# A change to a kernel

A Trainium2 kernel in Tile. Each change is traced through the code before it is run; then its result is given, and at the end why.

## The inputs

The reference program's inputs, by name, type and shape:

~~~text
L0_attn_x: float32 [16, 512, 128]
L0_attn_qkv_w: float32 [128, 128]
L0_attn_temp: float32 [16, 1]
L0_attn_out_w: float32 [128, 128]
L0_attn_out_b: float32 [128]
L0_ffn_W1: float32 [4, 128, 512]
L0_ffn_b1: float32 [4, 512]
L0_ffn_W2: float32 [4, 512, 128]
L0_ffn_b2: float32 [4, 128]
L0_ffn_Wg: float32 [128, 4]
L0_ffn_bg: float32 [4]
L1_attn_w_qkv: float32 [128, 384]
L1_attn_w_proj: float32 [128, 128]
L1_attn_b_proj: float32 [128]
L1_ffn_expert_sel: float32 [32, 128]
L1_ffn_keys: float32 [32, 128, 64]
L1_ffn_values: float32 [32, 64, 128]
~~~

## The kernel

This version passes the check below.

~~~python
from contextlib import ExitStack
import concourse.bass as bass
import concourse.tile as tile
from concourse import mybir
from concourse._compat import with_exitstack
from concourse.masks import make_identity
F32 = mybir.dt.float32
F32R = mybir.dt.float32r
BF16 = mybir.dt.bfloat16
I32 = mybir.dt.int32
AF = mybir.ActivationFunctionType
ALU = mybir.AluOpType
AX = mybir.AxisListType
PSUM = bass.MemoryType.PSUM
DRAM = bass.MemoryType.DRAM
P = 128
NB = 16
T = 4
N = T * P
H = 16
HD = 8
E0, NC0 = 4, 4
E1, NC1 = 32, 16
UE = P // E1
TOPK = 4
LN_EPS = 1e-5
SCALE = HD**-0.5
HR = 3 * HD
KS = 4 * HR
KM = KS + 8
NKZ = 4
VS = 16
BLK = 256
BT = BLK // P
GROUPS = (((0, 4), (4, 10), (10, 16)), ((0, 4), (4, 10), (10, 16)))
XG = 9
GM = max(b - a for k in GROUPS for a, b in k)
MAXBLK = GM * N // BLK + E0 - 1
RING = 5
AHEAD = 1
GATES = 4
STATS = 6
FILL = 1
LEAD_IN = 11
LEAD = 24
BANKS_GELU = {"p1": 3, "p2": 2, "acc": 1, "mi": 2}
BANKS = {"p1": 3, "p2": 3, "acc": 1, "mi": 1}
SHARED = {"pr0": "hs", "pr1": "hh", "onl": "rb", "stage": "hh", "rope": "hl"}
@with_exitstack
def macaron(ctx: ExitStack, tc: tile.TileContext, a: dict, out: bass.AP):
    nc = tc.nc
    vec, act, gps, sync = nc.vector, nc.scalar, nc.gpsimd, nc.sync
    const = ctx.enter_context(tc.tile_pool(name="const", bufs=1))
    work = ctx.enter_context(tc.tile_pool(name="work", bufs=1))
    dram = ctx.enter_context(tc.tile_pool(name="dram", bufs=1, space=DRAM))
    pools = {"work": work, "const": const}
    banks = {}
    def share_psum(**bufs):
        if banks:
            pools["psum_stack"].close()
        stack = pools["psum_stack"] = ctx.enter_context(ExitStack())
        pools["ps"] = stack.enter_context(tc.tile_pool(name="ps", bufs=1, space=PSUM, reuse_waits="tile"))
        banks.update(bufs)
    share_psum(**BANKS_GELU)
    def psum(tag, shape=(P, N), dtype=F32):
        return pools["ps"].tile(list(shape), dtype, tag=tag, name=tag, bufs=banks[tag])
    def sb(tag, shape=(P, N), dtype=F32, bufs=1, pool="work"):
        return pools[pool].tile(list(shape), dtype, tag=SHARED.get(tag, tag), name=tag, bufs=bufs)
    def bc(ap, shape):
        return ap.to_broadcast(list(shape))
    def mm(out_, lhsT, rhs, start, stop):
        nc.tensor.matmul(out_, lhsT=lhsT, rhs=rhs, start=start, stop=stop)
    def mm3(out_, w, xs, start=True, stop=True):
        mm(out_, w[1], xs[0], start, False)
        mm(out_, w[0], xs[1], False, False)
        mm(out_, w[0], xs[0], False, stop)
    x = []
    def load_x(b):
        xb = const.tile([P, T, P], F32, tag=f"x{b}", name=f"x{b}")
        sync.dma_start(out=xb, in_=a["x"][b].rearrange("(p t) d -> p t d", t=T))
        x.append(xb)
    def held(name, shape, src, dtype=F32, pool="const"):
        t = sb(name, shape, dtype, pool=pool)
        sync.dma_start(out=t, in_=src)
        return t
    def split(name, cols, src, pool="const"):
        parts = [sb(name + p, (P, cols), F32R, pool=pool) for p in "hl"]
        for c in range(0, cols, N):
            w = min(N, cols - c)
            st = sb("stage", bufs=RING)[:, :w]
            sync.dma_start(out=st, in_=src[:, c : c + w])
            hi, lo = (p[:, c : c + w] for p in parts)
            act.copy(hi, st)
            vec.tensor_tensor(lo, st, hi, ALU.subtract)
        return parts
    def swap_pool(old, new, side):
        if old:
            stacks[old].close()
        stacks[new] = ctx.enter_context(ExitStack())
        pools[new] = stacks[new].enter_context(
            tc.tile_pool(name=new, bufs=1, side=side, reuse_waits="tile")
        )
    stacks = {}
    swap_pool(None, "lanes", "left")
    swap_pool(None, "early", "right")
    for b in range(*GROUPS[0][0]):
        load_x(b)
    ident = const.tile([P, P], F32, tag="ident", name="ident")
    make_identity(nc, ident)
    identb = const.tile([P, P], BF16, tag="identb", name="identb")
    vec.tensor_copy(identb, ident)
    identr = const.tile([P, P], F32R, tag="identr", name="identr")
    vec.tensor_copy(identr, ident)
    mhalf = const.tile([P, T], F32, tag="mhalf", name="mhalf")
    gps.memset(mhalf, -0.5)
    wg = held("wg", (P, E0), a["wg"])
    bg = held("bg", (P, E0), a["bg"])
    rank = held("rank", (P, E0), a["rank"])
    below = held("below", (P, P), a["below"], BF16)
    ones = held("ones", (P, P), a["ones"], BF16)
    onesf = held("onesf", (P, T * NB), a["onesf"])
    starts = held("starts", (P, MAXBLK), a["starts"])
    b1 = held("b1", (P, NC0, E0), a["b1"])
    b2 = held("b2", (P, E0), a["b2"])
    b2h = const.tile([P, E0], F32, tag="b2h", name="b2h")
    vec.tensor_scalar(b2h, b2, 0.5, None, ALU.mult)
    zero = sb("yrow", (P, BLK), bufs=2, pool="early")
    vec.memset(zero, 0.0)
    nblk = lambda k, g: (GROUPS[k][g][1] - GROUPS[k][g][0]) * N // BLK + E0 - 1
    rows_in, rows_out = [], []
    for g in range(max(len(k) for k in GROUPS)):
        n = max(nblk(k, g) for k in range(2) if g < len(GROUPS[k]))
        rows_in.append(dram.tile([n * BLK, P], F32, tag=f"rin{g}", name=f"rin{g}"))
        rows_out.append(dram.tile([n * BLK, P], F32, tag=f"rout{g}", name=f"rout{g}"))
    def clear(g, lo, hi):
        sync.dma_start(
            out=rows_in[g][lo * BLK : hi * BLK, :].rearrange("(p r) d -> p r d", p=P),
            in_=bc(zero.rearrange("p (r d) -> p r d", d=P)[:, :1, :], (P, (hi - lo) * BLK // P, P)),
        )
    w1s = dram.tile([E0, P, 2, NC0 * P], F32, tag="w1s", name="w1s")
    def stash(e):
        st = sb("stage", bufs=RING)
        sync.dma_start(out=st, in_=a["w1"][e])
        hi = sb("hs", dtype=F32R, bufs=RING)
        act.copy(hi, st)
        lo = sb("hl", dtype=F32R, bufs=RING)
        vec.tensor_tensor(lo, st, hi, ALU.subtract)
        yield
        for i, part in enumerate((hi, lo)):
            sync.dma_start(out=w1s[e, :, i, :], in_=part.bitcast(F32))
    def normed(bs, who, where, eng=None):
        most, *small = {"s": (STATS, F32, 2, "lanes"), "g": (GATES, F32, 2, "early")}.get(who, (1, F32, 2))
        n = len(bs)
        st = sb(who + "st", (P, most, T, 6), *small)
        mv = sb(who + "mv", (P, most, T, 2), *small)
        for i, b in enumerate(bs):
            for t in range(T):
                vec.bn_stats(st[:, i, t, :], x[b][:, t, :])
                vec.bn_aggr(mv[:, i, t, :], st[:, i, t, :])
        rs = sb(who + "rs", (P, most, T), *small)
        vec.tensor_scalar(rs[:, :n, :], mv[:, :n, :, 1], LN_EPS, None, ALU.add)
        gps.tensor_tensor(rs[:, :n, :], rs[:, :n, :], bc(mhalf[:, None, :], (P, n, T)), ALU.pow)
        yield
        xns = []
        for i, b in enumerate(bs):
            tag, bufs, pool = where(i)
            xn = sb(tag, (P, T, P), bufs=bufs, pool=pool)
            for t in range(T):
                (eng or vec).tensor_scalar(
                    xn[:, t, :], x[b][:, t, :], mv[:, i, t, 0:1], rs[:, i, t : t + 1], ALU.subtract, ALU.mult
                )
            xns.append(xn)
        return xns
    def turned(xn, ring="mi"):
        tp = psum(ring, xn.shape)
        for t in range(xn.shape[1]):
            nc.tensor.transpose(tp[:, t, :], xn[:, t, :], ident)
        return tp.rearrange("p t d -> p (t d)")
    def halves(tp, tags, bufs=1, pool="work"):
        xh = sb(tags[0], tp.shape, F32R, bufs, pool)
        act.copy(xh, tp)
        xl = sb(tags[1], tp.shape, F32R, bufs, pool)
        vec.tensor_tensor(xl, tp, xh, ALU.subtract)
        return xh, xl
    def add_back(b, yt, ring="mi"):
        tp = psum(ring, (P, T, P))
        for t in range(T):
            nc.tensor.transpose(tp[:, t, :], yt[:, t * P : (t + 1) * P], ident)
        vec.tensor_tensor(x[b], tp, x[b], ALU.add)
    def abreast(gens):
        gens = list(gens)
        while gens:
            gens = [g for g in gens if next(g, StopIteration) is not StopIteration]
            yield
    def staggered(gens):
        gens, live = list(gens), []
        while gens or live:
            live += gens[:1]
            del gens[:1]
            live = [g for g in live if next(g, StopIteration) is not StopIteration]
            yield
    groups = {}
    rows = {}
    def gates(k, g, bs):
        lo, hi = GROUPS[k][g]
        if bs[0] == lo:
            groups[k, g] = {"oh": sb("oh", (P, T * GM, E0), BF16, bufs=4, pool="early")}
        oh = groups[k, g]["oh"]
        xns = yield from normed(bs, "g", lambda i: ("xg", XG, "early"))
        yield
        yield from abreast(gate(k, b, xn, oh[:, (b - lo) * T : (b - lo + 1) * T, :]) for b, xn in zip(bs, xns))
    def gate(k, b, xn, oh):
        rows[k, b] = xn
        xf = sb("xf", bufs=GATES, pool="early")
        act.copy(xf, turned(xn))
        yield
        lp = psum("mi", (P, T, E0))
        for t in range(T):
            mm(lp[:, t, :], xf[:, t * P : (t + 1) * P], wg, True, True)
        lg = sb("lg0", (P, T, E0), bufs=GATES, pool="early")
        vec.tensor_tensor(lg, lp, bc(bg[:, None, :], (P, T, E0)), ALU.add)
        yield
        mx = sb("mx0", (P, T), bufs=GATES, pool="early")
        vec.tensor_reduce(mx, lg, AX.X, ALU.max)
        eq = sb("eq0", (P, T, E0), bufs=GATES, pool="early")
        vec.tensor_tensor(eq, lg, bc(mx[:, :, None], (P, T, E0)), ALU.is_equal)
        rk = sb("rk0", (P, T, E0), bufs=GATES, pool="early")
        vec.tensor_tensor(rk, eq, bc(rank[:, None, :], (P, T, E0)), ALU.mult)
        mr = sb("mr0", (P, T), bufs=GATES, pool="early")
        vec.tensor_reduce(mr, rk, AX.X, ALU.max)
        vec.tensor_tensor(oh, rk, bc(mr[:, :, None], (P, T, E0)), ALU.is_equal)
    def place(k, g):
        lo, hi = GROUPS[k][g]
        n = (hi - lo) * T
        nb = nblk(k, g)
        oh = groups[k, g]["oh"][:, :n, :]
        flat = oh.rearrange("p n e -> p (n e)")
        cp = psum("mi", (P, 2, n, E0))
        mm(cp[:, 0, :, :].rearrange("p n e -> p (n e)"), ones, flat, True, True)
        mm(cp[:, 1, :, :].rearrange("p n e -> p (n e)"), below, flat, True, True)
        cnt = sb("cnt", (P, T * GM, E0), pool="early")[:, :n, :]
        vec.tensor_copy(cnt, cp[:, 0, :, :])
        off = sb("off", (P, T * GM, E0), pool="early")[:, :n, :]
        vec.tensor_tensor(off, cp[:, 1, :, :], cnt, ALU.subtract)
        cum = sb("cum", (P, E0, T * GM), pool="early")[:, :, :n]
        for e in range(E0):
            vec.tensor_tensor_scan(cum[:, e, :], onesf[:, :n], cnt[:, :, e], 0.0, ALU.mult, ALU.add)
        vec.tensor_tensor(off, off, cum.rearrange("p e n -> p n e"), ALU.add)
        al = sb("al", (P, E0), I32, pool="early")
        vec.tensor_scalar(al, cum[:, :, n - 1], float(BLK - 1), None, ALU.add)
        sh = BLK.bit_length() - 1
        vec.tensor_scalar(al, al, sh, sh, ALU.logical_shift_right, ALU.logical_shift_left)
        alf = sb("alf", (P, E0), pool="early")
        vec.tensor_copy(alf, al)
        st = sb("st", (P, E0), pool="early")
        vec.tensor_tensor_scan(st, onesf[:, :E0], alf, 0.0, ALU.mult, ALU.add)
        vec.tensor_tensor(st, st, alf, ALU.subtract)
        vec.tensor_tensor(off, off, bc(st[:, None, :], (P, n, E0)), ALU.add)
        vec.tensor_tensor(off, off, oh, ALU.mult)
        posf = sb("posf", (P, T * GM), pool="early")[:, :n]
        vec.tensor_reduce(posf, off, AX.X, ALU.add)
        pos = sb("pos", (P, T * GM), I32, bufs=4, pool="early")
        groups[k, g]["placed"] = vec.tensor_copy(pos[:, :n], posf)
        groups[k, g]["pos"] = pos
        ge = sb("ge", (P, MAXBLK, E0), pool="early")[:, :nb, :]
        vec.tensor_tensor(
            ge, bc(starts[:, :nb, None], (P, nb, E0)), bc(st[:, None, :], (P, nb, E0)), ALU.is_ge
        )
        ids = sb("ids", (P, MAXBLK), bufs=2, pool="early")
        vec.tensor_reduce(ids[:, :nb], ge, AX.X, ALU.add)
        idi = sb("idi", (P, MAXBLK), I32, bufs=4, pool="early")
        vec.tensor_scalar(idi[:, :nb], ids[:, :nb], -1.0, None, ALU.add)
        groups[k, g]["ids"] = idi
        vec.tensor_tensor(ge[:, :, : E0 - 1], ge[:, :, : E0 - 1], ge[:, :, 1:], ALU.subtract)
        bp = sb("bp", (P, MAXBLK, NC0 + 1, E0), pool="early")[:, :nb, :, :]
        for c in range(NC0):
            vec.tensor_tensor(bp[:, :, c, :], ge, bc(b1[:, None, c, :], (P, nb, E0)), ALU.mult)
        vec.tensor_tensor(bp[:, :, NC0, :], ge, bc(b2h[:, None, :], (P, nb, E0)), ALU.mult)
        bias = sb("bias", (P, MAXBLK, NC0 + 1), bufs=4, pool="early")
        vec.tensor_reduce(bias[:, :nb, :], bp, AX.X, ALU.add)
        groups[k, g]["bias"] = bias
    def scatter(k, g):
        lo, hi = GROUPS[k][g]
        pos = groups[k, g]["pos"]
        key = f"scatter{k}{g}"
        for b in range(lo, hi):
            for t in range(T):
                i = (b - lo) * T + t
                ins = gps.indirect_dma_start(
                    out=rows_in[g][:, :],
                    out_offset=bass.IndirectOffsetOnAxis(ap=pos[:, i : i + 1], axis=0),
                    in_=rows[k, b][:, t, :],
                    in_offset=None,
                ).ins
                if i:
                    tc.declare_no_dep(ins, group=key, reason="no two tokens have the same position")
                tc.add_to_no_dep_group(key, ins)
                yield
    def load_block(k, g, j):
        e = nc.values_load(
            groups[k, g]["ids"][0:1, j : j + 1],
            engines=[mybir.EngineType.SP],
            min_val=0,
            max_val=E0 - 1,
            skip_runtime_bounds_check_because="it counts which of the E0 experts start by then, less one",
        )
        xb = sb("xb", (P, BT, P), bufs=AHEAD + 1, pool="early")
        groups[k, g]["load"] = sync.dma_start(
            out=xb, in_=rows_in[g][j * BLK : (j + 1) * BLK, :].rearrange("(p t) d -> p t d", t=BT)
        )
        w1 = sb("bw1", (P, 2, NC0 * P), F32R, bufs=AHEAD + 1, pool="early")
        sync.dma_start(out=w1.bitcast(F32), in_=w1s[bass.ds(e, 1)].rearrange("o p k n -> p (o k) n"))
        w2 = sb("bw2", (P, NC0 * P), bufs=AHEAD + 1, pool="early")
        sync.dma_start(out=w2, in_=a["w2"][bass.ds(e, 1)].rearrange("o p n -> p (o n)"))
        return halves(turned(xb, "p2"), ("bxh", "bxl"), AHEAD + 1, "early"), (w1[:, 0, :], w1[:, 1, :]), w2
    def block(k, g, j, xs, w1, w2):
        bias = groups[k, g]["bias"]
        acc = psum("acc", (P, BLK))
        for c in range(NC0):
            hp = psum("p1", (P, BLK))
            mm3(hp, [m[:, c * P : (c + 1) * P] for m in w1], xs)
            hs = sb("hs", (P, BLK), bufs=RING)
            act.activation(hs, hp, AF.Gelu, bias=bias[:, j, c : c + 1])
            mm(acc, w2[:, c * P : (c + 1) * P], hs, c == 0, c == NC0 - 1)
        yt = sb("ysT", (P, BT, P), bufs=2, pool="early")
        act.activation(
            yt.rearrange("p t d -> p (t d)"), acc, AF.Identity, bias=bias[:, j, NC0 : NC0 + 1], scale=0.5
        )
        yr = sb("yrow", (P, BT, P), bufs=2, pool="early")
        vec.tensor_copy(yr, turned(yt, "p2").rearrange("p (t d) -> p t d", t=BT))
        sync.dma_start(out=rows_out[g][j * BLK : (j + 1) * BLK, :].rearrange("(p t) d -> p t d", t=BT), in_=yr)
    def blocks(k, g, due=()):
        n = nblk(k, g)
        due = list(due)
        for j in range(n + AHEAD):
            if len(due) <= j < n:
                due.append(load_block(k, g, j))
            if j >= AHEAD:
                block(k, g, j - AHEAD, *due.pop(0))
    def gather(k, g, b):
        pos = groups[k, g]["pos"]
        for t in range(T):
            i = (b - GROUPS[k][g][0]) * T + t
            gps.indirect_dma_start(
                out=x[b][:, t, :],
                out_offset=None,
                in_=rows_out[g][: nblk(k, g) * BLK, :],
                in_offset=bass.IndirectOffsetOnAxis(ap=pos[:, i : i + 1], axis=0),
                compute_op=ALU.add,
            )
    def stats(bs):
        xns = yield from normed(bs, "s", lambda i: lane_ring(i, 0))
        yield
        yield from abreast(stat(*c) for c in zip(bs, xns, range(STATS)))
    def lane_ring(lane, i):
        if lane < 2:
            return f"s{i}", 2, "work"
        if lane < 4:
            return ("hh", "hl")[lane - 2], RING, "work"
        return f"f{lane}{i}", 1, "lanes"
    def stat(b, xn, lane):
        def buf(tag, shape=(P, N), dtype=F32):
            if tag in ("s0", "s1", "s2", "s3", "s4"):
                ring, bufs, pool = lane_ring(lane, int(tag[1]))
                return sb(ring, shape, dtype, bufs, pool)
            return sb(tag, shape, dtype, STATS, "lanes")
        tp = turned(xn)
        xh = buf("s1", dtype=F32R)
        act.copy(xh, tp)
        xl = buf("s2", dtype=F32R)
        vec.tensor_tensor(xl, tp, xh, ALU.subtract)
        xs = (xh, xl)
        yield
        wp = psum("mi")
        mm3(wp, wtok, xs)
        wsq = buf("s4")
        ss = buf("ss", (P, 1))
        act.activation(wsq, wp, AF.Square, accum_out=ss)
        w = buf("s3")
        vec.tensor_copy(w, wp)
        yield
        rn = buf("rn", (P, 1))
        vec.tensor_scalar(rn, ss, 1e-24, None, ALU.max)
        vec.reciprocal(rn, rn)
        hn = buf("hn", (P, H))
        vec.tensor_scalar(hn, headt, rn, None, ALU.mult)
        yield
        sp = psum("mi", (P, T, H))
        for t in range(T):
            mm(sp[:, t, :], wsq[:, t * P : (t + 1) * P], hn, True, True)
        mx = buf("mxs", (P, T))
        vec.tensor_reduce(mx, sp, AX.X, ALU.max)
        ex = buf("exs", (P, T, H))
        vec.tensor_tensor(ex, sp, bc(mx[:, :, None], (P, T, H)), ALU.subtract)
        act.activation(ex, ex, AF.Exp)
        yield
        den = buf("dens", (P, T))
        vec.tensor_reduce(den, ex, AX.X, ALU.add)
        rden = buf("rdens", (P, T))
        vec.reciprocal(rden, den)
        pi = buf("pi", (P, T, H))
        vec.tensor_tensor(pi, ex, bc(rden[:, :, None], (P, T, H)), ALU.mult)
        pix = buf("s0", (P, T * H, HD))
        vec.tensor_copy(pix, bc(pi.rearrange("p t h -> p (t h)")[:, :, None], (P, T * H, HD)))
        yield
        tp = turned(pix.rearrange("p (t h) d -> p t (h d)", t=T))
        pit = buf("s2")
        spi = buf("spi", (P, 1))
        act.activation(pit, tp, AF.Copy, accum_out=spi)
        prod = buf("s1")
        dr = buf("dr", (P, 1))
        vec.scalar_tensor_tensor(prod, pit, 1.0, wsq, ALU.mult, ALU.mult, accum_out=dr)
        rp = buf("rp", (P, 1))
        vec.tensor_scalar(rp, spi, 1e-8, None, ALU.add)
        vec.reciprocal(rp, rp)
        at = buf("at", (P, 1))
        vec.tensor_scalar(at, dr, rp, 1.0, ALU.mult, ALU.add)
        vec.reciprocal(at, at)
        ot = buf("s4")
        vec.scalar_tensor_tensor(ot, w, at, pit, ALU.mult, ALU.mult)
        yield
        yp = psum("mi")
        mm(yp, wout, ot, True, True)
        yt = buf("s1")
        act.activation(yt, yp, AF.Identity, bias=bout, scale=-1.0)
        yield
        add_back(b, yt)
    relu_in = {}
    def relu_prep(b):
        (xn,) = yield from normed((b,), "r", lambda i: ("s0", 2, "work"))
        yield
        tp = turned(xn)
        xs = halves(tp, ("s1", "s2"), 2)
        xf = sb("s4", bufs=2)
        act.copy(xf, tp)
        yield
        lp = psum("mi", (P, T, E1))
        for t in range(T):
            mm(lp[:, t, :], xf[:, t * P : (t + 1) * P], wsel, True, True)
        g = sb("g", (P, T, E1 + TOPK))
        vec.memset(g[:, :, E1:], -1.0)
        act.activation(g[:, :, :E1], lp, AF.Sigmoid)
        yield
        top = sb("top", (P, T, 8))
        rest = sb("rest", (P, T, E1 + TOPK))
        for t in range(T):
            vec.max(top[:, t, :], g[:, t, :E1])
        vec.memset(top[:, :, TOPK:], -1.0)
        yield
        for t in range(T):
            vec.match_replace(rest[:, t, :], top[:, t, :], g[:, t, :], 0.0)
        yield
        gf = sb("gf", (P, T, E1))
        vec.tensor_tensor(gf, g[:, :, :E1], rest[:, :, :E1], ALU.subtract)
        gs = sb("gs", (P, T, 3, E1), BF16)
        vec.tensor_copy(gs[:, :, 0, :], gf)
        vec.tensor_tensor(gf, gf, gs[:, :, 0, :], ALU.subtract)
        vec.tensor_copy(gs[:, :, 1, :], gf)
        vec.tensor_tensor(gs[:, :, 2, :], gf, gs[:, :, 1, :], ALU.subtract)
        yield
        tp = psum("mi", (3 * E1, N), BF16)
        for t in range(T):
            nc.tensor.transpose(tp[:, t * P : (t + 1) * P], gs[:, t, :, :].rearrange("p k e -> p (k e)"), identb)
        gt = sb("gt", (3 * E1, N), BF16)
        act.copy(gt, tp)
        yield
        gp = psum("mi")
        mm(gp, sel1, gt, True, True)
        gate_ = sb("s3", bufs=2)
        act.copy(gate_, gp)
        relu_in[b] = (xs, gate_)
    def relu(b, hurried):
        xs, gate_ = relu_in.pop(b)
        acc = psum("acc")
        for c in range(NC1):
            hp = psum("p1")
            mm3(hp, [w[:, c * P : (c + 1) * P] for w in keys], xs)
            hg = sb("hs", bufs=RING)
            vec.scalar_tensor_tensor(hg, hp, 0.0, gate_, ALU.max, ALU.mult)
            hh = sb("hh", dtype=F32R, bufs=RING)
            act.copy(hh, hg)
            hl = sb("hl", dtype=F32R, bufs=RING)
            (vec if hurried or c % 4 == 3 else gps).tensor_tensor(hl, hg, hh, ALU.subtract)
            mm3(acc, [w[:, c * P : (c + 1) * P] for w in vals], (hh, hl), c == 0, c == NC1 - 1)
            yield
        yt = sb("yt", bufs=2)
        act.activation(yt, acc, AF.Copy, scale=0.5)
        add_back(b, yt, "p2")
    def store(b):
        sync.dma_start(out=out[b].rearrange("(p t) d -> p t d", t=T), in_=x[b])
    pads = {}
    def make_pads():
        swap_pool("early", "late", "right")
        late = pools["late"]
        pat = late.tile([P, 4], F32, tag="pat", name="pat")
        sync.dma_start(out=pat, in_=a["pat"])
        for i in range(2):
            t = late.tile([P, T, H + 1, VS], F32, tag=f"v{i}", name=f"v{i}")
            gps.memset(t, 0.0)
            gps.memset(t[:, :, :, HD : HD + 1], 1.0)
            pads[f"v{i}"] = t
            yield
        for i in range(NKZ):
            for j in range(4):
                t = late.tile([KM, N], F32R, tag=f"kz{i}{j}", name=f"kz{i}{j}")
                gps.memset(t[:KS, :].bitcast(F32), 0.0)
                vec.tensor_copy(t[KS:KM, :], bc(pat[KS:KM, j : j + 1], (KM - KS, N)))
                pads[f"kz{i}{j}"] = t
                yield
    ready = {}
    def attn_prep(b):
        (xn,) = yield from normed((b,), "a", lambda i: ("s0", 2, "work"), eng=gps)
        yield
        xs = halves(turned(xn), ("s4", "s0"), 2)
        yield
        d = ready[b] = {}
        for n in ("q", "k"):
            t12 = []
            for part, tab in ((n, wts["cos"]), (n + "s", wts["sin"])):
                pp = psum("mi")
                mm3(pp, wts[part], xs)
                t = sb("rope", bufs=RING)
                vec.tensor_tensor(t, pp, tab, ALU.mult)
                t12.append(t)
                yield
            f = t12[0]
            gps.tensor_tensor(f, f, t12[1], ALU.add)
            h = sb("qkh", dtype=F32R, bufs=2, pool="late")
            act.copy(h, f)
            lo = sb("qkl", dtype=F32R, pool="late")
            gps.tensor_tensor(lo, f, h, ALU.subtract)
            dt = dram.tile([H, HR, N], F32, tag=f"{n}d", name=f"{n}d", bufs=2)
            for i, s in enumerate((h, h, lo) if n == "q" else (h, lo, h)):
                gps.dma_start(out=dt[:, i * HD : (i + 1) * HD, :], in_=s.bitcast(F32))
            d[n] = dt
            yield
        vp = pads[f"v{b % 2}"]
        wv = wts["v"]
        vps = psum("mi", (P, T, P))
        for t in range(T):
            tok = slice(t * P, (t + 1) * P)
            mm(vps[:, t, :], xs[1][:, tok], wv[0], True, False)
            mm(vps[:, t, :], xs[0][:, tok], wv[1], False, False)
            mm(vps[:, t, :], xs[0][:, tok], wv[0], False, True)
        for t in range(T):
            act.copy(vp[:, t, :H, :HD], vps[:, t, :].rearrange("p (h d) -> p h d", d=HD))
    units = {}
    def load_unit(u):
        b, g = divmod(u, 4)
        d = ready[b]
        qt = sb("qt", (KM, N), F32R, bufs=NKZ, pool="late")
        sync.dma_start(out=qt[:KS, :].bitcast(F32), in_=d["q"][4 * g : 4 * g + 4].rearrange("h r n -> (h r) n"))
        kz = []
        for j in range(4):
            t = pads[f"kz{u % NKZ}{j}"]
            sync.dma_start(out=t[HR * j : HR * (j + 1), :].bitcast(F32), in_=d["k"][4 * g + j])
            kz.append(t)
        units[u] = qt, kz
    def maxima(u):
        qt, kz = units[u]
        mneg = sb("mneg", (P, T, 4), bufs=3, pool="late")
        for t in range(T):
            for j in range(4):
                sp = psum("p1")
                mm(sp, qt[:KS, t * P : (t + 1) * P], kz[j][:KS, :], True, True)
                vec.tensor_reduce(mneg[:, t, j : j + 1], sp, AX.X, ALU.max, negate=True)
                if t < T - 1 or j < 3:
                    yield
        mh = sb("mh", (P, T, 4, 2), F32R, bufs=3, pool="late")
        vec.tensor_copy(mh[:, :, :, 0], mneg)
        vec.tensor_tensor(mh[:, :, :, 1], mneg, mh[:, :, :, 0], ALU.subtract)
        tp = psum("mi", (8, N), F32R)
        for t in range(T):
            nc.tensor.transpose(tp[:, t * P : (t + 1) * P], mh[:, t, :, :].rearrange("p j k -> p (j k)"), identr)
        act.copy(qt[KS:KM, :], tp)
        yield
    behind = []
    accs = {}
    def score(u, kt, j):
        qt, kz = units[u]
        sp = psum("p2")
        mm(sp, kz[j][:KM, kt * P : (kt + 1) * P], qt[:KM, :], True, True)
        pr = sb(f"pr{kt % 2}", bufs=RING)
        act.activation(pr, sp, AF.Exp, scale=SCALE)
        behind.append((u, kt, j, pr))
    def products(od):
        four = behind[:4]
        del behind[:4]
        u, kt = four[0][:2]
        b, g = divmod(u, 4)
        if kt == 0:
            accs[u] = psum("acc")
        acc = accs[u]
        with tc.manual_schedule(engines={mybir.EngineType.PE}):
            for *_, j, pr in reversed(four):
                vh = pads[f"v{b % 2}"][:, kt, 4 * g + j : 4 * g + j + 2, :].rearrange("p h d -> p (h d)")
                mm(acc[32 * j : 32 * j + 32, :], vh, pr, kt == 0, kt == T - 1)
        if kt == T - 1:
            os = sb("os", bufs=2, pool="late")
            act.copy(os, accs.pop(u))
            act.dma_start(out=od[b][g], in_=os)
    def attn_end(b, od):
        rows_ = od.rearrange("g (j r) n -> (g j) r n", r=32)
        ov = sb("ov", pool="late")
        gps.dma_start(out=ov, in_=rows_[:, :HD, :])
        den = sb("den", (P, N // HD), pool="late")
        gps.dma_start(out=den, in_=rows_[:, HD, :].rearrange("h (c w) -> h c w", c=HD))
        vec.reciprocal(den, den)
        rd = dram.tile([H, N], F32, tag="rd", name="rd", bufs=2)
        gps.dma_start(out=rd.rearrange("h (c w) -> h c w", c=HD), in_=den)
        rb = sb("rb", pool="late")
        gps.dma_start(out=rb, in_=bc(rd[:, None, :], (H, HD, N)))
        gps.tensor_tensor(ov, ov, rb, ALU.mult)
        oh = sb("onh", dtype=F32R, pool="late")
        act.copy(oh, ov)
        ol = sb("onl", dtype=F32R, pool="late")
        gps.tensor_tensor(ol, ov, oh, ALU.subtract)
        yield
        yp = psum("mi")
        mm3(yp, wts["proj"], (oh, ol))
        yt = sb("yt", bufs=2)
        act.activation(yt, yp, AF.Identity, bias=wts["bproj"])
        yield
        add_back(b, yt)
    def run(gen):
        for _ in gen:
            pass
    def abreast_of(group, most):
        lo, hi = group
        n = -(-(hi - lo) // most)
        cuts = [lo + (hi - lo) * i // n for i in range(n + 1)]
        return [range(p, q) for p, q in zip(cuts, cuts[1:])]
    def relus(hurried=0, after=None, beside=(), from_=0):
        beside = iter(beside)
        run(relu_prep(0))
        yield
        for b in range(NB):
            prep = relu_prep(b + 1) if b + 1 < NB else iter(())
            for _ in relu(b, b < hurried):
                next(prep, None)
                if b >= from_:
                    next(beside, None)
            run(prep)
            if after:
                after(b)
            yield
        run(beside)
    nk = [len(k) for k in GROUPS]
    run(abreast(gates(0, 0, (b,)) for b in range(*GROUPS[0][0])))
    place(0, 0)
    clear(0, 0, rows_in[0].shape[0] // BLK)
    run(scatter(0, 0))
    hold = ExitStack()
    hold.enter_context(tc.issue_after(groups[0, 0]["placed"].ins))
    stashed = [stash(e) for e in range(E0)]
    for gen in stashed:
        next(gen)
    for b in range(GROUPS[0][0][1], NB):
        load_x(b)
    run(abreast(stashed))
    due = [load_block(0, 0, 0)]
    with tc.issue_after(groups[0, 0]["load"].ins):
        for g in range(1, len(rows_in)):
            clear(g, 0, rows_in[g].shape[0] // BLK)
    wtok = split("wtok", P, a["wtok"])
    temp = held("temp", (P, H), a["temp"])
    heads = held("heads", (P, H), a["heads"])
    headt = const.tile([P, H], F32, tag="headt", name="headt")
    vec.tensor_tensor(headt, heads, temp, ALU.mult)
    wout = held("wout", (P, P), a["wout"])
    bout = held("bout", (P, 1), a["bout"])
    wsel = held("wsel", (P, E1), a["wsel"])
    sel1 = held("sel1", (3 * E1, P), a["sel1"], BF16)
    def gathered(k, g):
        for b in range(*GROUPS[k][g]):
            gather(k, g, b)
    carry = []
    for g in range(1, nk[0]):
        for bs in abreast_of(GROUPS[0][g], GATES):
            run(abreast([gates(0, g, bs)] + carry))
            carry = []
        place(0, g)
        carry = [scatter(0, g)]
    hold.close()
    for g in range(nk[0]):
        if g == nk[0] - 1:
            run(abreast(carry))
            carry = []
        blocks(0, g, due)
        due = ()
        last = None
        for bs in abreast_of(GROUPS[0][g], STATS):
            for b in bs:
                gather(0, g, b)
            run(abreast([stats(bs)] + carry + ([gates(1, g, last)] if last else [])))
            carry, last = [], bs
        for bs in abreast_of((last[0], last[-1] + 1), GATES):
            run(gates(1, g, bs))
        place(1, g)
        carry = [scatter(1, g)]
    run(abreast(carry))
    swap_pool("lanes", "weights", "left")
    keys = split("keys", NC1 * P, a["keys"], pool="weights")
    vals = split("vals", NC1 * P, a["vals"], pool="weights")
    nu, ns = 4 * NB, 64 * NB
    agenda = {}
    wts = {}
    ods = {}
    maxs = (s for u in range(nu) for s in maxima(u))
    taken = 0
    loaded = 0
    def spread(gen, steps):
        for s in steps:
            agenda.setdefault(s, []).append(gen)
    def load_to(n):
        nonlocal loaded
        while loaded < min(n, nu):
            load_unit(loaded)
            loaded += 1
    def take(n):
        nonlocal taken
        while taken < min(n, ns):
            next(maxs, None)
            taken += 1
    def lead_in():
        yield from make_pads()
        for n in ("q", "qs", "k", "ks", "v", "proj"):
            wts[n] = split("w" + n, P, a["w" + n], pool="late")
            yield
        for n, shape in (("bproj", (P, 1)), ("cos", (P, N)), ("sin", (P, N))):
            wts[n] = held(n, shape, a[n], pool="late")
        for b in range(1, NB):
            spread(attn_prep(b), [64 * b - 100 + 4 * i for i in range(9)] + [64 * b - 48])
        for _ in attn_prep(0):
            yield
            yield
        for s in sorted(k for k in agenda if k < 0):
            for gen in agenda[s]:
                next(gen, None)
            yield
        load_to(NKZ - 1)
        yield
        for n in range(0, LEAD, 2):
            take(n + 2)
            yield
    first = relus(FILL, beside=lead_in(), from_=LEAD_IN)
    for g in range(nk[1]):
        if g == nk[1] - 1:
            next(first)
        blocks(1, g)
        if g == nk[1] - 1:
            share_psum(**BANKS)
            for _ in range(FILL):
                next(first)
        gathered(1, g)
    run(first)
    for s in range(ns):
        u, n = divmod(s, 16)
        if s % 64 == 0:
            ods[s // 64] = dram.tile([4, P, N], F32, tag="od", name="od", bufs=2)
        score(u, *divmod(n, 4))
        for gen in agenda.get(s, ()):
            next(gen, None)
        if n == 2:
            load_to(u + NKZ)
        take(s + 1 + LEAD)
        if len(behind) > 7:
            products(ods)
            if (s - 7) % 64 == 60:
                spread(attn_end((s - 7) // 64, ods[(s - 7) // 64]), (s + 1, s + 25, s + 28))
        if s == ns - 48:
            second = relus(after=store)
            next(second)
    while behind:
        products(ods)
    end = attn_end(NB - 1, ods[NB - 1])
    next(end)
    for s in sorted(k for k in agenda if k >= ns):
        for gen in agenda[s]:
            next(gen, None)
    next(second)
    run(end)
    run(second)
def _constants():
    import ml_dtypes
    import numpy as np
    f = np.float32
    inv = f(1.0) / f(10000.0) ** (np.arange(0, HD, 2, dtype=f) / f(HD)) * f(3.0)
    ang = np.arange(N, dtype=f)[:, None] * inv[None, :]
    tabs = []
    for v, sign in ((np.cos(ang), 1.0), (np.sin(ang), -1.0)):
        v = v.astype(f).reshape(P, T, HD // 2, 1) * np.array([sign, 1.0], f)
        v = v.reshape(P, T, HD).transpose(2, 1, 0).reshape(HD, N)
        tabs.append(np.tile(v, (H, 1)))
    sel1 = np.zeros((3, E1, P), f)
    for e in range(E1):
        sel1[:, e, e * UE : (e + 1) * UE] = 1.0
    heads = np.zeros((P, H), f)
    heads[np.arange(P), np.arange(P) // HD] = 1.0
    pat = np.zeros((P, 4), f)
    for j in range(4):
        pat[KS + 2 * j : KS + 2 * j + 2, j] = 1.0
    return {
        "cos": tabs[0],
        "sin": tabs[1],
        "below": np.triu(np.ones((P, P), f), 1).astype(ml_dtypes.bfloat16),
        "ones": np.ones((P, P), ml_dtypes.bfloat16),
        "onesf": np.ones((P, T * NB), f),
        "starts": np.tile(np.arange(MAXBLK, dtype=f) * BLK, (P, 1)),
        "sel1": sel1.reshape(3 * E1, P).astype(ml_dtypes.bfloat16),
        "heads": heads,
        "pat": pat,
        "rank": np.tile(np.arange(E0, 0, -1, dtype=f), (P, 1)),
    }
def kernel(**inputs):
    import numpy as np
    import concourse.bacc as bacc
    from concourse.bass_utils import run_bass_kernel_spmd
    v = {k: np.asarray(t) for k, t in inputs.items()}
    wqkv = v["L1_attn_w_qkv"].reshape(P, 3, P)
    swapped = wqkv.reshape(P, 3, P // 2, 2)[:, :, :, ::-1].reshape(P, 3, P)
    laid = {
        "x": v["L0_attn_x"],
        "wtok": v["L0_attn_qkv_w"].T,
        "temp": np.broadcast_to(v["L0_attn_temp"].reshape(1, H), (P, H)),
        "wout": v["L0_attn_out_w"].T,
        "bout": v["L0_attn_out_b"].reshape(P, 1),
        "w1": v["L0_ffn_W1"],
        "b1": v["L0_ffn_b1"].reshape(E0, NC0, P).transpose(2, 1, 0),
        "w2": v["L0_ffn_W2"].reshape(E0, NC0, P, P).transpose(0, 2, 1, 3).reshape(E0, P, NC0 * P),
        "b2": v["L0_ffn_b2"].T,
        "wg": v["L0_ffn_Wg"],
        "bg": np.broadcast_to(v["L0_ffn_bg"].reshape(1, E0), (P, E0)),
        "wq": wqkv[:, 0],
        "wqs": swapped[:, 0],
        "wk": wqkv[:, 1],
        "wks": swapped[:, 1],
        "wv": wqkv[:, 2],
        "wproj": v["L1_attn_w_proj"],
        "bproj": v["L1_attn_b_proj"].reshape(P, 1),
        "wsel": v["L1_ffn_expert_sel"].T,
        "keys": v["L1_ffn_keys"].reshape(E1, P, NC1, UE).transpose(1, 2, 0, 3).reshape(P, NC1 * P),
        "vals": v["L1_ffn_values"].reshape(E1, NC1, UE, P).transpose(0, 2, 1, 3).reshape(P, NC1 * P),
        **_constants(),
    }
    nc = bacc.Bacc("TRN2", target_bir_lowering=False, num_devices=1)
    arrays, aps = {}, {}
    for name, t in laid.items():
        t = np.ascontiguousarray(t)
        arrays[f"in_{name}"] = t
        aps[name] = nc.dram_tensor(f"in_{name}", t.shape, mybir.dt.from_np(t.dtype), kind="ExternalInput").ap()
    out = nc.dram_tensor("out", (NB, N, P), F32, kind="ExternalOutput").ap()
    with tile.TileContext(nc, schedule_with_timeline_sim=True) as tc:
        macaron(tc, aps, out)
    r = run_bass_kernel_spmd(nc, [arrays], core_ids=[0])
    return r.results[0]["out"]
~~~

## The check

Each version is built for the chip and then run in the instruction-level simulator with its race detector on. The run must end, and the outputs must be finite and agree with the reference within bounds. A version can fail by a data race, a semaphore race, a deadlock, NaN or inf, wrong values, a read of memory that it has not written, or a refusal by the build. The simulator fills memory that was never written with NaN and refuses most reads of bytes that still belong to an earlier tile. Tile gives a tile its slot at its first write; tiles of one tag take their slots in the order in which the code first writes them, while other ready work may be reordered; a deadlock over slots is found when the kernel is built.

## Change 1, to the kernel above

~~~diff
--- before.py
+++ after.py
@@ -37,7 +37,9 @@
 GM = max(b - a for k in GROUPS for a, b in k)
 MAXBLK = GM * N // BLK + E0 - 1
 RING = 5
-AHEAD = 1
+AHEAD = 2
+CLEAR = 3
+PAIR = 2
 GATES = 4
 STATS = 6
 FILL = 1
@@ -137,21 +139,16 @@
             out=rows_in[g][lo * BLK : hi * BLK, :].rearrange("(p r) d -> p r d", p=P),
             in_=bc(zero.rearrange("p (r d) -> p r d", d=P)[:, :1, :], (P, (hi - lo) * BLK // P, P)),
         )
-    w1s = dram.tile([E0, P, 2, NC0 * P], F32, tag="w1s", name="w1s")
+    w1s = sb("w1s", (P, E0, 2, NC0 * P), F32R, pool="early")
     def stash(e):
         st = sb("stage", bufs=RING)
         sync.dma_start(out=st, in_=a["w1"][e])
-        hi = sb("hs", dtype=F32R, bufs=RING)
-        act.copy(hi, st)
-        lo = sb("hl", dtype=F32R, bufs=RING)
-        vec.tensor_tensor(lo, st, hi, ALU.subtract)
-        yield
-        for i, part in enumerate((hi, lo)):
-            sync.dma_start(out=w1s[e, :, i, :], in_=part.bitcast(F32))
+        act.copy(w1s[:, e, 0, :], st)
+        vec.tensor_tensor(w1s[:, e, 1, :], st, w1s[:, e, 0, :], ALU.subtract)
     def normed(bs, who, where, eng=None):
-        most, *small = {"s": (STATS, F32, 2, "lanes"), "g": (GATES, F32, 2, "early")}.get(who, (1, F32, 2))
+        most, *small = {"s": (PAIR, F32, 4, "lanes"), "g": (GATES, F32, 3, "early")}.get(who, (1, F32, 2))
         n = len(bs)
-        st = sb(who + "st", (P, most, T, 6), *small)
+        st = sb(who + "st", (P, most, T, 6), F32, 1, *small[2:])
         mv = sb(who + "mv", (P, most, T, 2), *small)
         for i, b in enumerate(bs):
             for t in range(T):
@@ -201,34 +198,37 @@
             yield
     groups = {}
     rows = {}
-    def gates(k, g, bs):
+    def gates(k, g, bs, ring=lambda i: ("xf", GATES, "early")):
         lo, hi = GROUPS[k][g]
         if bs[0] == lo:
             groups[k, g] = {"oh": sb("oh", (P, T * GM, E0), BF16, bufs=4, pool="early")}
         oh = groups[k, g]["oh"]
         xns = yield from normed(bs, "g", lambda i: ("xg", XG, "early"))
         yield
-        yield from abreast(gate(k, b, xn, oh[:, (b - lo) * T : (b - lo + 1) * T, :]) for b, xn in zip(bs, xns))
-    def gate(k, b, xn, oh):
+        yield from abreast(
+            gate(k, g, b, xns[i], oh[:, (b - lo) * T : (b - lo + 1) * T, :], ring(i)) for i, b in enumerate(bs)
+        )
+    def gate(k, g, b, xn, oh, ring):
         rows[k, b] = xn
-        xf = sb("xf", bufs=GATES, pool="early")
+        xf = sb(ring[0], bufs=ring[1], pool=ring[2])
         act.copy(xf, turned(xn))
         yield
         lp = psum("mi", (P, T, E0))
         for t in range(T):
             mm(lp[:, t, :], xf[:, t * P : (t + 1) * P], wg, True, True)
-        lg = sb("lg0", (P, T, E0), bufs=GATES, pool="early")
+        lg = sb("lg0", (P, T, E0), bufs=STATS, pool="early")
         vec.tensor_tensor(lg, lp, bc(bg[:, None, :], (P, T, E0)), ALU.add)
         yield
-        mx = sb("mx0", (P, T), bufs=GATES, pool="early")
+        mx = sb("mx0", (P, T), bufs=STATS, pool="early")
         vec.tensor_reduce(mx, lg, AX.X, ALU.max)
-        eq = sb("eq0", (P, T, E0), bufs=GATES, pool="early")
+        eq = sb("eq0", (P, T, E0), bufs=STATS, pool="early")
         vec.tensor_tensor(eq, lg, bc(mx[:, :, None], (P, T, E0)), ALU.is_equal)
-        rk = sb("rk0", (P, T, E0), bufs=GATES, pool="early")
+        rk = sb("rk0", (P, T, E0), bufs=STATS, pool="early")
         vec.tensor_tensor(rk, eq, bc(rank[:, None, :], (P, T, E0)), ALU.mult)
-        mr = sb("mr0", (P, T), bufs=GATES, pool="early")
+        mr = sb("mr0", (P, T), bufs=STATS, pool="early")
         vec.tensor_reduce(mr, rk, AX.X, ALU.max)
-        vec.tensor_tensor(oh, rk, bc(mr[:, :, None], (P, T, E0)), ALU.is_equal)
+        ins = vec.tensor_tensor(oh, rk, bc(mr[:, :, None], (P, T, E0)), ALU.is_equal)
+        groups[k, g].setdefault("chosen", []).append(ins)
     def place(k, g):
         lo, hi = GROUPS[k][g]
         n = (hi - lo) * T
@@ -309,7 +309,9 @@
             out=xb, in_=rows_in[g][j * BLK : (j + 1) * BLK, :].rearrange("(p t) d -> p t d", t=BT)
         )
         w1 = sb("bw1", (P, 2, NC0 * P), F32R, bufs=AHEAD + 1, pool="early")
-        sync.dma_start(out=w1.bitcast(F32), in_=w1s[bass.ds(e, 1)].rearrange("o p k n -> p (o k) n"))
+        sync.dma_start(
+            out=w1.bitcast(F32), in_=w1s.bitcast(F32)[:, bass.ds(e, 1), :, :].rearrange("p o k n -> p (o k) n")
+        )
         w2 = sb("bw2", (P, NC0 * P), bufs=AHEAD + 1, pool="early")
         sync.dma_start(out=w2, in_=a["w2"][bass.ds(e, 1)].rearrange("o p n -> p (o n)"))
         return halves(turned(xb, "p2"), ("bxh", "bxl"), AHEAD + 1, "early"), (w1[:, 0, :], w1[:, 1, :]), w2
@@ -329,14 +331,18 @@
         yr = sb("yrow", (P, BT, P), bufs=2, pool="early")
         vec.tensor_copy(yr, turned(yt, "p2").rearrange("p (t d) -> p t d", t=BT))
         sync.dma_start(out=rows_out[g][j * BLK : (j + 1) * BLK, :].rearrange("(p t) d -> p t d", t=BT), in_=yr)
-    def blocks(k, g, due=()):
+    def blocks(k, g, beside=()):
         n = nblk(k, g)
-        due = list(due)
+        due = []
+        beside = iter(beside)
         for j in range(n + AHEAD):
-            if len(due) <= j < n:
+            if j < n:
                 due.append(load_block(k, g, j))
+                with tc.issue_after(groups[k, g]["load"].ins):
+                    next(beside, None)
             if j >= AHEAD:
                 block(k, g, j - AHEAD, *due.pop(0))
+        run(beside)
     def gather(k, g, b):
         pos = groups[k, g]["pos"]
         for t in range(T):
@@ -348,10 +354,11 @@
                 in_offset=bass.IndirectOffsetOnAxis(ap=pos[:, i : i + 1], axis=0),
                 compute_op=ALU.add,
             )
-    def stats(bs):
-        xns = yield from normed(bs, "s", lambda i: lane_ring(i, 0))
-        yield
-        yield from abreast(stat(*c) for c in zip(bs, xns, range(STATS)))
+    def stats(g, bs, first):
+        xns = yield from normed(bs, "s", lambda i: lane_ring(first + i, 0))
+        yield
+        yield from abreast(stat(*c) for c in zip(bs, xns, range(first, STATS)))
+        yield from gates(1, g, bs, lambda i: lane_ring(first + i, 2))
     def lane_ring(lane, i):
         if lane < 2:
             return f"s{i}", 2, "work"
@@ -648,20 +655,20 @@
     nk = [len(k) for k in GROUPS]
     run(abreast(gates(0, 0, (b,)) for b in range(*GROUPS[0][0])))
     place(0, 0)
-    clear(0, 0, rows_in[0].shape[0] // BLK)
-    run(scatter(0, 0))
-    hold = ExitStack()
-    hold.enter_context(tc.issue_after(groups[0, 0]["placed"].ins))
-    stashed = [stash(e) for e in range(E0)]
-    for gen in stashed:
-        next(gen)
     for b in range(GROUPS[0][0][1], NB):
         load_x(b)
-    run(abreast(stashed))
-    due = [load_block(0, 0, 0)]
-    with tc.issue_after(groups[0, 0]["load"].ins):
-        for g in range(1, len(rows_in)):
-            clear(g, 0, rows_in[g].shape[0] // BLK)
+    clear(0, 0, rows_in[0].shape[0] // BLK)
+    ahead = [gates(0, 1, bs) for bs in abreast_of(GROUPS[0][1], GATES)]
+    for i, gen in enumerate(ahead):
+        with tc.issue_after(groups[0, 0]["chosen"][1].ins if i == 0 else groups[0, 0]["placed"].ins):
+            next(gen)
+    run(scatter(0, 0))
+    with tc.issue_after(groups[0, 0]["placed"].ins):
+        for e in range(E0):
+            stash(e)
+        for gen in ahead:
+            run(gen)
+    place(0, 1)
     wtok = split("wtok", P, a["wtok"])
     temp = held("temp", (P, H), a["temp"])
     heads = held("heads", (P, H), a["heads"])
@@ -674,28 +681,24 @@
     def gathered(k, g):
         for b in range(*GROUPS[k][g]):
             gather(k, g, b)
-    carry = []
-    for g in range(1, nk[0]):
-        for bs in abreast_of(GROUPS[0][g], GATES):
-            run(abreast([gates(0, g, bs)] + carry))
-            carry = []
-        place(0, g)
-        carry = [scatter(0, g)]
-    hold.close()
+    blocks(0, 0, beside=(clear(g, j, min(j + CLEAR, n)) for g in (1, 2) for n in (rows_in[g].shape[0] // BLK,) for j in range(0, n, CLEAR)))
+    run(scatter(0, 1))
+    for bs in abreast_of(GROUPS[0][2], GATES):
+        run(gates(0, 2, bs))
+    place(0, 2)
+    carry = [scatter(0, 2)]
     for g in range(nk[0]):
         if g == nk[0] - 1:
             run(abreast(carry))
             carry = []
-        blocks(0, g, due)
-        due = ()
-        last = None
+        if g:
+            blocks(0, g)
         for bs in abreast_of(GROUPS[0][g], STATS):
             for b in bs:
                 gather(0, g, b)
-            run(abreast([stats(bs)] + carry + ([gates(1, g, last)] if last else [])))
-            carry, last = [], bs
-        for bs in abreast_of((last[0], last[-1] + 1), GATES):
-            run(gates(1, g, bs))
+            run(abreast(carry))
+            carry = []
+            run(abreast(stats(g, bs[i : i + PAIR], i) for i in range(0, len(bs), PAIR)))
         place(1, g)
         carry = [scatter(1, g)]
     run(abreast(carry))
~~~

### Trace

1. The hunks in order.
 - Constants: `AHEAD` goes from 1 to 2, and `CLEAR = 3` and `PAIR = 2` are new.
 - `w1s` moves from DRAM to an F32R SBUF tile in `early`. `stash` becomes a plain function writing its slices.
 - `normed`: "s" gets 2 entries and 4 bufs, "g" gets 3 bufs, and every `st` tile has 1 buf.
 - `gates`/`gate`: `xf` takes its ring from an argument, the small tags get `STATS` bufs, and a "chosen" list is kept.
 - `load_block`: the w1 copy reads SBUF at a register offset.
 - `blocks`: `due` is replaced by `beside`, stepped under `issue_after`.
 - `stats`: takes `g, bs, first` and ends with `gates(1, g, bs, ...)`.
 - Prologue: `load_x` is earlier, group 1's gates are started early, and group 1 is placed before `blocks(0, 0)`.
 - Main: clears run beside `blocks(0, 0)`, and stats run in pairs.

2. Names and arguments. For "s", `small` is `[F32, 4, "lanes"]`, so `sb(..., F32, 1, *small[2:])` gets pool lanes. For the default, `small[2:]` is empty and the pool is work. `st` is written by `bn_stats` and read by `bn_aggr` before any yield, so one buffer only serialises. `GM`, `rows_in` and `groups[0, 0]["chosen"][1]` exist when used, since all four gates of group (0,0) have run by then.

3. Does 3 bufs for `gmv` suffice with four gates abreast in the prologue? The fourth `gmv` waits for the `xn` ops of b=0, which come later in code but need nothing from the fourth. Ready work may pass, and those ops depend only on b=0's own tiles and a free `xg` slot. There is no cycle.

4. `ahead`: `abreast_of((4,10), 4)` gives ranges 4-6 and 7-9. The first generator has `bs[0] == lo` and creates `groups[0,1]`; the second finds it. Their edges point to `chosen[1]` and `placed`, both of which depend only on group (0,0). `load_x` has appended x[4..15] before either runs.

5. `xg`, 9 slots: 4 rows for (0,0) plus 6 for (0,1) makes 10. The tenth needs one scattered row of (0,0), and `run(scatter(0, 0))` stands before `run(gen)`. For (0,2), 16 rows in all need 7 released; `scatter(0, 1)` stands before those gates. For (1,0), `run(abreast(carry))` issues `scatter(0,2)` before the stats. Later groups follow the same pattern. `pos`, `idi`, `bias` and `oh` have 4 bufs: the fifth, for (1,1), needs (0,0), whose blocks and gathers are earlier in code.

6. Clears. rows_in[0] has 11 blocks and the others 15 each. Pieces of 3 blocks are 768 rows, 6 per partition, 5 pieces per buffer, 10 in all. `blocks(0,0)` steps `beside` at j = 0..10, so all ten go out by j = 9. `scatter(0, 1)` and `scatter(0, 2)` come later. The first scatter of each depends on all clears of its tensor.

7. Could `zero` deadlock `yrow`? `zero` holds one of 2 slots until the clear at j=9, which is ordered behind load 9. Block 0 writes `yr` at j=2 and block 1 at j=3. With strict rotation, block 1 would wait for `zero` while holding a `p2` bank, block 2's transpose would want that bank, and load 9 would never come. Slots, however, are taken from the pool of free ones: block 1 takes block 0's slot once its output DMA is done. All `yr` tiles pass through that single slot until the clears end, so progress holds.

8. `AHEAD = 2`: L0, L1, L2 take the 3 slots of `xb`, `bw1`, `bw2`, `bxh`, `bxl`. B0 at j=2 precedes L3 at j=3 in code, a middle trip j=6 runs L6 then B4, and j=11, 12 run B9 and B10 with no load. In `load_block`, `p2` is evacuated by copies that need `bxh` and `bxl` slots freed by earlier blocks only.

9. w1 copy: `w1s` is written whole by `stash(0..3)` (hi and lo, 512 columns each) before `load_block`. The source keeps partitions in dim 0, and the register offset moves along the partition by 4 KiB per expert. `values_load` bounds e by 0..3. Source and destination are both seen as F32, so no cast is asked of the SP queue. The DMA carries bits already rounded by `act.copy` and the subtract.

10. Stats in pairs: six batches give first = 0, 2, 4 and lanes 0-5; four give 0, 2. `smv` has 4 bufs for 3 generators and `gmv` 3 for 3. The first generator reaches `gates(1, g, bs)` in the same round but ahead of the others, so `groups[1,g]` exists. `xf` in `lane_ring(lane, 2)` follows `pit`, which `ot` has finished with. In `hh`, 5 slots cover xn, s1, s2, s4, s3; pix then takes the place of xn, and so on. Gates read x[b] after `add_back` in code order.

11. Space in bytes per partition, padded to 32. const: 37,280 (x 32,768). work: three 10,240 rings, five 4,096 rings, `yt` 4,096, small 4,032; sum 59,328. early: `w1s` 16,384, `xg` 18,432, `xf` 8,192, block tiles 29,696, `yrow` 2,048, `oh` 768, gate tags 1,536, normed 960, place 4,864; sum 82,880. lanes: 20,480 + 5,184 + 576 = 26,240. Together: 205,728.

12. Step 11 is not the peak. After `swap_pool("lanes", "weights", "left")`, keys and vals take 32,768 while early is still open: 37,280 + 59,328 + 32,768 + 82,880 = 212,256. The limit is 224 KiB less 16 KiB, about 208 KiB, so a few hundred bytes are left. It fits, narrowly; any small reserve of the builder is not printed.

13. Weighing. No wrong index, unwritten read or unordered access was found. The riskiest new access is the dynamic read of `w1s`; it is closed by the stash writes to all four experts of the same tracked tile before `blocks(0, 0)`. The remaining risks are the few hundred bytes left and the `yrow` slot held by `zero`, which the free-pool allocation resolves. The forecast is that the version passes.

Verdict before the run: it passes the check (chance of passing: 77 in 100).

### Result

The version passed the check.

## Why change 1 passed

A near version deadlocked:

~~~text
DeadlockException: Deadlock detected!
Tile g_8288 (needed by I-8289, InstMemset from kernel.py::446) is waiting for a slot of tag 'g' (without tag= or offset=, a tile's tag is its name) of pool 'work' (bufs=1); all of that tag's slots are held by g_7370.
Tile mi_3862 (needed by I-3863, InstMatmult from kernel.py::74) is waiting for a slot of tag 'mi' (without tag= or offset=, a tile's tag is its name) of pool 'ps' (bufs=2); all of that tag's slots are held by mi_3849, mi_3856.
[cut]
~~~

From that version to this one:

~~~diff
--- before.py
+++ after.py
@@ -199,5 +199,5 @@
     groups = {}
     rows = {}
-    def gates(k, g, bs):
+    def gates(k, g, bs, ring=lambda i: ("xf", GATES, "early")):
         lo, hi = GROUPS[k][g]
         if bs[0] == lo:
@@ -206,8 +206,10 @@
         xns = yield from normed(bs, "g", lambda i: ("xg", XG, "early"))
         yield
-        yield from abreast(gate(k, g, b, xn, oh[:, (b - lo) * T : (b - lo + 1) * T, :]) for b, xn in zip(bs, xns))
-    def gate(k, g, b, xn, oh):
+        yield from abreast(
+            gate(k, g, b, xns[i], oh[:, (b - lo) * T : (b - lo + 1) * T, :], ring(i)) for i, b in enumerate(bs)
+        )
+    def gate(k, g, b, xn, oh, ring):
         rows[k, b] = xn
-        xf = sb("xf", bufs=GATES, pool="early")
+        xf = sb(ring[0], bufs=ring[1], pool=ring[2])
         act.copy(xf, turned(xn))
         yield
@@ -215,14 +217,14 @@
         for t in range(T):
             mm(lp[:, t, :], xf[:, t * P : (t + 1) * P], wg, True, True)
-        lg = sb("lg0", (P, T, E0), bufs=GATES, pool="early")
+        lg = sb("lg0", (P, T, E0), bufs=STATS, pool="early")
         vec.tensor_tensor(lg, lp, bc(bg[:, None, :], (P, T, E0)), ALU.add)
         yield
-        mx = sb("mx0", (P, T), bufs=GATES, pool="early")
+        mx = sb("mx0", (P, T), bufs=STATS, pool="early")
         vec.tensor_reduce(mx, lg, AX.X, ALU.max)
-        eq = sb("eq0", (P, T, E0), bufs=GATES, pool="early")
+        eq = sb("eq0", (P, T, E0), bufs=STATS, pool="early")
         vec.tensor_tensor(eq, lg, bc(mx[:, :, None], (P, T, E0)), ALU.is_equal)
-        rk = sb("rk0", (P, T, E0), bufs=GATES, pool="early")
+        rk = sb("rk0", (P, T, E0), bufs=STATS, pool="early")
         vec.tensor_tensor(rk, eq, bc(rank[:, None, :], (P, T, E0)), ALU.mult)
-        mr = sb("mr0", (P, T), bufs=GATES, pool="early")
+        mr = sb("mr0", (P, T), bufs=STATS, pool="early")
         vec.tensor_reduce(mr, rk, AX.X, ALU.max)
         ins = vec.tensor_tensor(oh, rk, bc(mr[:, :, None], (P, T, E0)), ALU.is_equal)
@@ -357,5 +359,5 @@
         yield
         yield from abreast(stat(*c) for c in zip(bs, xns, range(first, STATS)))
-        yield from gates(1, g, bs)
+        yield from gates(1, g, bs, lambda i: lane_ring(first + i, 2))
     def lane_ring(lane, i):
         if lane < 2:
~~~

The tightest place is the end of `stats`, where three pairs run abreast and six `gate` calls step together. In each, `turned(xn)` takes one of two `mi` banks, and only `act.copy(xf, ...)` releases it. In the near version every `xf` came from one tag with `GATES` = 4 slots. The first slot frees once the first gate's `lp` matmuls have read it, and `lp` needs an `mi` bank. In code order all six transposes precede the first `lp`. Transposes five and six therefore hold both banks, their copies wait for `xf`, and `lp` waits for a bank.

The message fits: `mi_3862`, wanted by an `InstMatmult` from `mm`, waits while `mi_3849` and `mi_3856` hold the tag. That these are the fifth and sixth transposes is likely; the `xf` line is cut. `g_8288` is probably downstream.

The deciding rule comes from the task's slot order and the code: a tag's tiles are first written in code order, so `lp` cannot pass the transposes. `lambda i: lane_ring(first + i, 2)` gives lanes 0 and 1 two slots of `s2`, lanes 2 and 3 the five-slot `hh` and `hl`, and lanes 4 and 5 `f42` and `f52`. No copy then waits for another gate's `lp`.

On a chip. No chip run of this version is shown, and a pass in the simulator leaves that open.

The trace in hindsight. The forecast was right. Step 10 decided it only in part: it checked what `xf` follows in its ring, but never set six gates against two `mi` banks, the cycle the near version met. One detail there is false for lanes 2 and 3: "follows `pit`". In the five-slot rotation the same step uses, `xf` is the eleventh tile and falls on the slot of `pix`, the sixth.

The recounted sums hold: 205,728, then 212,256 of about 208 KiB, with a few hundred bytes left. The result settles the doubt in step 12 about a builder reserve, and shows that `zero` holding a `yrow` slot in step 7 causes no deadlock here; strict rotation there was not run.

To carry over. When a change runs more generators abreast, count, for each PSUM tile drained into an SBUF ring, whether that ring has a slot per generator; otherwise tiles still to be drained can hold all the banks that the ring's own readers need.
